# A change to a kernel

A Trainium2 kernel in raw Bass. Each change is traced through the code before it is run; then its result is given, and at the end why.

## The inputs

From the reference program:

~~~python
kernel_name = 'mk_seq_preln_d2_jaxref_r8_4c46e1'
~~~

The reference program's inputs, by name, type and shape:

~~~text
L0_attn_x: float32 [4, 1024, 128]
L0_attn_ln1_g: float32 [128]
L0_attn_ln1_b: float32 [128]
L0_attn_ln2_g: float32 [128]
L0_attn_ln2_b: float32 [128]
L0_attn_rms_in_w: float32 [128]
L0_attn_Wq: float32 [128, 128]
L0_attn_Wk: float32 [128, 128]
L0_attn_Wv: float32 [128, 256]
L0_attn_conv_q_w: float32 [128, 4]
L0_attn_conv_k_w: float32 [128, 4]
L0_attn_conv_v_w: float32 [256, 4]
L0_attn_Wa: float32 [128, 4]
L0_attn_dt_bias: float32 [4]
L0_attn_A_log: float32 [4]
L0_attn_Wb: float32 [128, 4]
L0_attn_Wg: float32 [128, 256]
L0_attn_o_norm_w: float32 [64]
L0_attn_Wo: float32 [256, 128]
L0_attn_W2: float32 [128, 128]
L0_attn_b2: float32 [128]
L0_ffn_gate_w: float32 [128, 8]
L0_ffn_exp_gate: float32 [8, 128, 176]
L0_ffn_exp_up: float32 [8, 128, 176]
L0_ffn_exp_down: float32 [8, 176, 128]
L0_ffn_sh_gate: float32 [2, 128, 176]
L0_ffn_sh_up: float32 [2, 128, 176]
L0_ffn_sh_down: float32 [2, 176, 128]
L1_attn_Wq: float32 [128, 128]
L1_attn_bq: float32 [128]
L1_attn_Wdown: float32 [128, 32]
L1_attn_bdown: float32 [32]
L1_attn_Wup: float32 [32, 256]
L1_attn_bup: float32 [256]
L1_attn_Wout: float32 [128, 128]
L1_attn_bout: float32 [128]
L1_ffn_router_w: float32 [128, 8]
L1_ffn_router_b: float32 [8]
L1_ffn_w1: float32 [8, 128, 512]
L1_ffn_b1: float32 [8, 512]
L1_ffn_w2: float32 [8, 512, 128]
L1_ffn_b2: float32 [8, 128]
L1_ffn_ow1: float32 [128, 512]
L1_ffn_ob1: float32 [512]
L1_ffn_ow2: float32 [512, 128]
L1_ffn_ob2: float32 [128]
~~~

## The kernel

This version passes the check below. Parts that the changes do not touch are left out, as marked.

~~~python
import numpy as np
import concourse.bass as bass
from concourse import mybir
from contextlib import ExitStack
F32 = mybir.dt.float32
I32 = mybir.dt.int32
U32 = mybir.dt.uint32
ALU = mybir.AluOpType
ACT = mybir.ActivationFunctionType
AX = mybir.AxisListType
B, T, D = 4, 1024, 128
P = 128
STEPS = T // P
TILES = B * STEPS
H, KD, VD, TAPS = 4, 32, 64, 4
KEYS, VALS = H * KD, H * VD
CHUNKS = (2 * KEYS + VALS) // P
GATES = VALS + 2 * H
LN_EPS, RMS_EPS = 1e-5, 1e-6
LOWEST_DECAY = -104.0
# ... lines 21 to 26 stand in the diff
def spread(ap, axis, n):
    shape = list(ap.shape)
    return ap.unsqueeze(axis).to_broadcast(shape[:axis] + [n] + shape[axis:])
def named_signals(nc, ctx, layer=""):
    made = {}
    @ctx.callback
    def _():
        nc.clear_and_free_semaphores(list(made.values()))
# ... lines 35 to 40 left out
def delta_rule_layer(nc, ctx0, x_all, const, w, x_loaded, LOADED, psum):
    with ExitStack() as ctx:
        def sb(name, shape, dt=F32):
            return ctx.enter_context(nc.sbuf_tensor(name, shape, dt))
        S = named_signals(nc, ctx)
        xc = sb("xc", [P, B, D])
# ... lines 47 to 52 left out
        stats = sb("stats", [P, B, 6])
        mean_var = sb("mean_var", [P, B, 2])
        var_eps = sb("var_eps", [P, B])
        rstd = sb("rstd", [P, B])
# ... lines 57 to 66 left out
        qk = sb("qk", [P, B, 2 * H, KD])
# ... lines 68 to 83 left out
        prod = conv_acc
# ... lines 85 to 102 left out
        bank = psum
# ... lines 104 to 107 left out
        def wait_apart(engine, semaphore, value):
            engine.wait_ge(semaphore, value)
            engine.sem_inc(S("waited_apart"), 1)
        def mean_and_variance(dve, src, tag, t):
# ... lines 112 to 119 left out
            nc.vector.tensor_scalar(var_eps[:], mean_var[:, :, 1], LN_EPS, None, ALU.add).then_inc(S(tag + "_var"), 1)
# ... lines 121 to 126 left out
        def inverse_root(pool, dst, src, tag, out_tag, t):
            pool.wait_ge(S(tag), t + 1)
            n = src.free_size() if callable(src.free_size) else src.free_size
            nc.gpsimd.tensor_tensor(dst, src, const["minus_half"][:, 0:n], ALU.pow).then_inc(S(out_tag), 1)
# ... lines 131 to 151 left out
                    nc.gpsimd.tensor_tensor(g_masked[:, j], spread(const["after"][:], 1, H),
                                            spread(sm[:, G, j, :], 2, P), ALU.mult).then_inc(S("g_masked"), 1)
# ... lines 154 to 169 left out
                    nc.gpsimd.tensor_copy(inv[:, hh], spread(const["eye"][:], 1, B)).then_inc(S("inv_eye"), 1)
# ... lines 171 to 235 left out
        def _(dve):
            dve.sem_inc(S("pre_gelu"), 1)
            with dve.Fori(0, STEPS) as t:
                nc.vector.tensor_copy(xc[:], x_all[:, bass.ds(t * B, B), :]).then_inc(S("xc"), 1)
# ... lines 240 to 251 left out
                for i in range(TAPS):
                    for c in range(CHUNKS):
                        tap = const["conv_w"][:, c, i:i + 1]
                        src = conv_in[:, c, :, i:i + P]
                        if i == 0:
                            dve.wait_ge(S("conv_in"), CHUNKS * t + c + 1)
                            ins = nc.vector.tensor_scalar(conv_acc[:, c], src, tap, None, ALU.mult)
                        else:
                            dve.wait_ge(S("conv_acc"), TAPS * CHUNKS * t + CHUNKS * (i - 1) + c + 1)
                            ins = nc.vector.scalar_tensor_tensor(conv_acc[:, c], src, tap, conv_acc[:, c], ALU.mult, ALU.add)
                        ins.then_inc(S("conv_acc"), 1)
                dve.wait_ge(S("conv_acc"), TAPS * CHUNKS * (t + 1))
                for j in range(B):
                    dve.wait_ge(S("gate"), B * t + j + 1)
                    ins = nc.vector.tensor_tensor(ab[:, j, :], low[j][:, VALS:GATES], const["dt_bias"][:], ALU.add)
# ... lines 267 to 312 left out
                for hh in range(H):
                    dve.wait_ge(S("kk_ps"), H * t + hh + 1)
                    for j in range(B):
                        ins = nc.vector.scalar_tensor_tensor(a_mat[:, hh, j, :], low[hh][:, j * P:(j + 1) * P], sm[:, NEG_BETA, j, hh:hh + 1],
# ... lines 317 to 344 left out
                for j in range(B):
                    ins = nc.vector.scalar_tensor_tensor(state[:, j], state[:, j], small_exp[:, 2 * B * H + j:2 * B * H + j + 1], update[:, j], ALU.mult, ALU.add)
# ... lines 347 to 368 left out
        def _(pe):
            mm, tr = nc.tensor.matmul, nc.tensor.transpose
            eye = const["eye"]
            with pe.Fori(0, STEPS) as t:
# ... lines 373 to 414 left out
                for hh in range(H):
                    rows = slice(hh * KD, (hh + 1) * KD)
# ... lines 417 to 420 left out
                for hh in range(H):
                    rows = slice(hh * KD, (hh + 1) * KD)
# ... lines 423 to 436 left out
                for l in range(NL):
# ... lines 438 to 448 left out
                    for hh in range(H):
                        pe.wait_ge(S("prod"), H * NL * t + H * l + hh + 1)
# ... lines 451 to 506 left out
                for j in range(B):
                    last = mm(low[0][:, j * P:(j + 1) * P], z2_t[:, j, :], w["w_2"][:], start=True, stop=True)
                last.then_inc(S("w2_ps"), 1)
def inverse_root(nc, pool, S, const, dst, src, n, ready, done, t):
    pool.wait_ge(S(ready), t + 1)
    nc.gpsimd.tensor_tensor(dst, src, const["minus_half"][:, 0:n], ALU.pow).then_inc(S(done), 1)
def token_layers(nc, x_all, y_all, over_all, onehot_all, expert_all, const, w, psum):
    with ExitStack() as ctx:
        def sb(name, shape, dt=F32):
# ... lines 516 to 522 stand in the diff
        mean_var = sb("m_mean_var", [P, B, 2])
        var_eps = sb("m_var_eps", [P, B])
        rstd = sb("m_rstd", [P, B])
        logits = sb("m_logits", [P, B, E])
        top = sb("m_top", [P, B, E])
        top_at = sb("m_top_at", [P, B, E], U32)
        top_at_f = sb("m_top_at_f", [P, B, E])
        pick = sb("m_pick", [P, 3, B, E])
        shifted = sb("m_shifted", [P, B, E])
        exp_l = sb("m_exp_l", [P, B, E])
        kept = sb("m_kept", [P, B, E])
# ... lines 534 to 552 stand in the diff
        prob_sum = sb("m_prob_sum", [P, B, HEADS])
        prob_inv = sb("m_prob_inv", [P, B, HEADS])
# ... lines 555 to 562 stand in the diff
        r_top = sb("m_r_top", [P, B, E])
        r_at = sb("m_r_at", [P, B, E], U32)
# ... lines 565 to 576 stand in the diff
                last = nc.vector.bn_aggr(mean_var[:, j, :], stats[:, j, :])
            last.then_inc(S(tag + "_aggr"), 1)
            dve.wait_ge(S(tag + "_aggr"), t + 1)
# ... lines 580 to 650 stand in the diff
                for j in range(B):
                    last = nc.vector.max(top[:, j, :], logits[:, j, :])
                last.then_inc(S("top"), 1)
                wait_apart(dve, S("top"), t + 1)
                nc.vector.tensor_tensor(shifted[:], logits[:], spread(top[:, :, 0], 2, E), ALU.subtract).then_inc(S("shifted"), 1)
                for j in range(B):
                    last = nc.vector.max_index(top_at[:, j, :], top[:, j, :], logits[:, j, :])
# ... lines 658 to 666 left out
                dve.wait_ge(S("picked"), t + 1)
                dve.wait_ge(S("exp_l"), t + 1)
                nc.vector.tensor_tensor(kept[:], pick[:, 2], exp_l[:], ALU.mult).then_inc(S("kept"), 1)
                dve.wait_ge(S("kept"), t + 1)
                nc.vector.tensor_reduce(kept_sum[:], kept[:], AX.X, ALU.add).then_inc(S("kept_sum"), 1)
                dve.wait_ge(S("kept_sum"), t + 1)
                nc.vector.reciprocal(kept_inv[:], kept_sum[:]).then_inc(S("kept_inv"), 1)
# ... lines 674 to 736 stand in the diff
                for j in range(B):
                    last = nc.vector.max(r_top[:, j, :], r_logits[:, j, :])
                last.then_inc(S("r_top"), 1)
                wait_apart(dve, S("r_top"), t + 1)
                for j in range(B):
                    last = nc.vector.max_index(r_at[:, j, :], r_top[:, j, :], r_logits[:, j, :])
                last.then_inc(S("r_at"), 1)
                wait_apart(dve, S("r_at"), t + 1)
# ... lines 745 to 829 stand in the diff
            return ctx.enter_context(nc.sbuf_tensor(name, shape, dt))
        S = named_signals(nc, ctx, "capacity_")
        bank = psum
        n_slots = E * CAP
        blocks = n_slots // P
        zeros = sb("c_zeros", [P, n_slots // P, D])
        totals = sb("c_totals", [P, E, B, STEPS])
        running = sb("c_running", [P, E, B * STEPS])
        before = sb("c_before", [P, E, B, STEPS])
# ... lines 839 to 844 left out
        rows = sb("c_rows", [P, blocks, D])
        rows_t = sb("c_rows_t", [P, n_slots])
        hidden = sb("c_hidden", [P, 2, 4, CAP])
        y_t = sb("c_y_t", [P, n_slots])
# ... lines 849 to 854 left out
        def _(sp):
# ... lines 856 to 858 left out
            sp.dma_start(rows[:], slots_in.rearrange("(c p) d -> p c d", p=P)).then_inc(S("rows"), 16)
# ... lines 860 to 864 left out
            sp.wait_ge(S("stored"), 16 * STEPS)
# ... lines 866 to 880 left out
        def _(dve):
# ... lines 882 to 893 left out
            nc.vector.tensor_tensor(before[:].rearrange("p e b t -> p (e b t)"), running[:].rearrange("p e n -> p (e n)"),
                                    totals[:].rearrange("p e b t -> p (e b t)"), ALU.subtract).then_inc(S("before"), 1)
# ... lines 896 to 900 left out
            nc.vector.tensor_reduce(rank[:], own[:], AX.X, ALU.add).then_inc(S("rank"), 1)
            dve.wait_ge(S("rank"), 1)
            nc.vector.tensor_scalar(late[:], rank[:], float(CAP), None, ALU.is_gt).then_inc(S("late"), 1)
            nc.vector.scalar_tensor_tensor(slot_f[:, 0], expert_all[:], float(CAP), rank[:], ALU.mult, ALU.add).then_inc(S("slot_raw"), 1)
            dve.wait_ge(S("late"), 1)
            dve.wait_ge(S("slot_raw"), 1)
            nc.vector.scalar_tensor_tensor(slot_f[:, 1], late[:], float(4 * E * T), slot_f[:, 0], ALU.mult, ALU.add).then_inc(S("slot_f"), 1)
# ... lines 908 to 912 left out
            for n in range(3):
                cols = min(4, blocks - 4 * n) * P
                dve.wait_ge(S("rows_t_ps"), n + 1)
                nc.vector.tensor_copy(rows_t[:, 512 * n:512 * n + cols], bank[5 + n][:, 0:cols]).then_inc(S("rows_t"), 1)
# ... lines 917 to 925 left out
        def _(act):
            for e in range(E):
                for c in range(4):
# ... lines 929 to 931 left out
                    nc.scalar.activation(hidden[:, e % 2, c, :], bank[1 + c][:, 0:CAP], ACT.Relu, bias=const["b1"][:, e, c:c + 1]).then_inc(S("c_hidden"), 1)
                act.wait_ge(S("c_y_ps"), e + 1)
                nc.scalar.activation(y_t[:, e * CAP:(e + 1) * CAP], bank[5 + e % 2][:, 0:CAP], ACT.Identity, bias=const["e_b2"][:, e:e + 1]).then_inc(S("c_y"), 1)
        @block.tensor
        def _(pe):
            mm, tr = nc.tensor.matmul, nc.tensor.transpose
            eye = const["eye"]
            seen = onehot_all[:].rearrange("p n e -> p (n e)")
            mm(bank[0][:, 0:TILES * E], const["up_to"][:], seen, start=True, stop=True).then_inc(S("count_ps"), 1)
            mm(bank[1][:, 0:TILES * E], const["ones"][:], seen, start=True, stop=True).then_inc(S("count_ps"), 1)
            pe.wait_ge(S("rows"), 16)
# ... lines 943 to 948 left out
            for e in range(E):
                for c in range(4):
                    if e >= 1:
                        pe.wait_ge(S("c_hidden"), 4 * (e - 1) + c + 1)
                    mm(bank[1 + c][:, 0:CAP], w["w1"][:, e, c * P:(c + 1) * P], rows_t[:, e * CAP:(e + 1) * CAP], start=True, stop=True).then_inc(S("c_hidden_ps"), 1)
# ... lines 954 to 963 left out
                    last.then_inc(S("y_rows_ps"), 1)
def build(nc, a, out):
    with ExitStack() as ctx:
        def sb(name, shape, dt=F32):
            return ctx.enter_context(nc.sbuf_tensor(name, shape, dt))
        signal = named_signals(nc, ctx)
        psum = [ctx.enter_context(nc.psum_tensor(f"bank{i}", [P, 512], F32)) for i in range(8)]
# ... lines 971 to 978 stand in the diff
        for name in ("eye", "after", "up_to", "own_head", "q_scale", "ones", "minus_half"):
            load(const, name, list(a[name].shape), a[name])
        load(const, "merge_low", [P, P], a["merge_low"], I32)
        load(const, "merge", [P, len(LEVELS), P], a["merge"], I32)
        for name, src in (("ln1_g", "L0_attn_ln1_g"), ("ln1_b", "L0_attn_ln1_b"), ("b2", "L0_attn_b2")):
            load(const, name, [P, D], row(a[src], D))
        for name, src in (("rms_in_w", "L0_attn_rms_in_w"), ("ln2_g", "L0_attn_ln2_g"), ("ln2_b", "L0_attn_ln2_b"), ("o_norm_w", "o_norm_w2")):
            load(const, name, [P, 1], a[src].rearrange("(p a) -> p a", a=1))
# ... lines 987 to 998 left out
        with nc.Block() as block:
            @block.sync
            def _(sp):
                for n, (dst, src) in enumerate(loads):
                    sp.dma_start(dst, src).then_inc(x_loaded, 16)
                for t in range(STEPS):
                    sp.dma_start(x_all[:, t * B:(t + 1) * B, :], x_dram[t]).then_inc(x_loaded, 16)
                sp.wait_ge(x_loaded, 16 * (len(loads) + STEPS))
            @block.scalar
            def _(act):
                act.wait_ge(x_loaded, 16 * (len(loads) + STEPS))
                nc.scalar.activation(exp_a[:], const["a_log"][:], ACT.Exp).then_inc(signal("exp_a"), 1)
# ... lines 1011 to 1019 left out
        w["down"] = sb("down_sb", [P, CHUNKS_F, D])
# ... lines 1021 to 1030 left out
        for name, src, n in (("bq", "bq", D), ("bup", "bup", 2 * D), ("bout", "L1_attn_bout", D), ("router_b", "L1_ffn_router_b", E), ("ob2", "L1_ffn_ob2", D)):
# ... lines 1032 to 1035 left out
        y_all = sb("y_all", [P, TILES, D])
        over_all = sb("over_all", [P, TILES, D])
        onehot_all = sb("onehot_all", [P, TILES, E])
        expert_all = sb("expert_all", [P, TILES])
        with nc.Block() as block:
            @block.sync
            def _(sp):
                for dst, src in loads:
                    sp.dma_start(dst, src).then_inc(signal("token_layers_loaded"), 16)
# ... lines 1045 to 1054 left out
        with nc.Block() as block:
            @block.sync
            def _(sp):
                for dst, src in loads:
                    sp.dma_start(dst, src).then_inc(signal("experts_loaded"), 16)
# ... lines 1060 to 1117 left out
~~~

## The check

Each version is built for the chip and then run in the instruction-level simulator with its race detector on. The run must end, and the outputs must be finite and agree with the reference within bounds. A version can fail by a data race, a semaphore race, a deadlock, NaN or inf, wrong values, a read of memory that it has not written, or a refusal by the build. The simulator fills memory that was never written with NaN and refuses most reads of bytes that still belong to an earlier tile.

## Change 1, to the kernel above

~~~diff
--- before.py
+++ after.py
@@ -21,6 +21,7 @@
 E, F, NETS = 8, 176, 10
 CHUNKS_F = -(-NETS * F // P)
 GROUPS = -(-CHUNKS_F // 4)
+NETBANKS = 3
 HEADS, HD, LATENT = 16, 8, 32
 FF, CAP = 512, 160
 LEVELS = (2, 4, 8, 16, 32, 64)
@@ -516,7 +517,6 @@
             return ctx.enter_context(nc.sbuf_tensor(name, shape, dt))
         S = named_signals(nc, ctx, "tokens_")
         bank = psum
-        xc = sb("m_xc", [P, B, D])
         y = sb("m_y", [P, B, D])
         y_t = sb("m_y_t", [P, B, P])
         stats = sb("m_stats", [P, B, 6])
@@ -534,19 +534,20 @@
         kept_sum = sb("m_kept_sum", [P, B])
         kept_inv = sb("m_kept_inv", [P, B])
         weight = sb("m_weight", [P, B, E])
-        act_gate = sb("m_act_gate", [P, 4, F])
+        act_gate = sb("m_act_gate", [P, NETBANKS, F])
         hidden = sb("m_hidden", [P, 2, NETS * F])
         hidden_t = sb("m_hidden_t", [P, 2, 4, P])
-        x2 = sb("m_x2", [P, B, D])
         z = sb("m_z", [P, B, D])
         z_t = sb("m_z_t", [P, B, P])
         latent = sb("m_latent", [LATENT, B * P])
         qk = sb("m_qk", [P, B, 2, 2, D // 2])
+        v_new = sb("m_v_new", [P, B, HD, HEADS])
         v = sb("m_v", [P, B, HD, HEADS])
         by_cos = sb("m_by_cos", [P, B * 2, 2, D // 2])
         by_sin = sb("m_by_sin", [P, B * 2, 2, D // 2])
         turned = sb("m_turned", [P, B * 2, HEADS, HD])
-        prod = sb("m_prod", [P, 2, HEADS, HEADS, HD])
+        qk_prod = sb("m_qk_prod", [P, 2, HEADS, HEADS, HD])
+        pv_prod = sb("m_pv_prod", [P, HEADS, HD, HEADS])
         score = sb("m_score", [P, B, HEADS, HEADS])
         score_max = sb("m_score_max", [P, B, HEADS])
         probs = sb("m_probs", [P, B, HEADS, HEADS])
@@ -555,8 +556,7 @@
         mixed = sb("m_mixed", [P, B, HEADS, HD])
         att_out = sb("m_att_out", [P, B, D])
         att_out_t = sb("m_att_out_t", [P, B, P])
-        x2_bias = sb("m_x2_bias", [P, B, D])
-        x3 = sb("m_x3", [P, B, D])
+        y3 = sb("m_y3", [P, B, D])
         y3_t = sb("m_y3_t", [P, B, P])
         over_h = sb("m_over_h", [P, 4, B * P])
         r_logits = sb("m_r_logits", [P, B, E])
@@ -565,12 +565,23 @@
         block = ctx.enter_context(nc.Block())
         flat = lambda ap: ap.rearrange("p b n -> p (b n)")
         tiles = lambda t: bass.ds(t * B, B)
+        tile_of = lambda t, j: x_all[:, bass.ds(t * B + j, 1), :].rearrange("p a d -> p (a d)")
+        net_bank = lambda n: bank[1 + n % NETBANKS]
         def wait_apart(engine, semaphore, value):
             engine.wait_ge(semaphore, value)
             engine.sem_inc(S("waited_apart"), 1)
+        def all_steps(engine, body):
+            body(0, None, None, None)
+            body(1, 0, None, None)
+            body(2, 1, 0, None)
+            with engine.Fori(2, STEPS - 1) as t:
+                body(t + 1, t, t - 1, t - 2)
+            body(None, STEPS - 1, STEPS - 2, STEPS - 3)
+            body(None, None, STEPS - 1, STEPS - 2)
+            body(None, None, None, STEPS - 1)
         def layernorm(dve, dst, src, tag, t):
             for j in range(B):
-                last = nc.vector.bn_stats(stats[:, j, :], src[:, j, :])
+                last = nc.vector.bn_stats(stats[:, j, :], src(j))
             last.then_inc(S(tag + "_stats"), 1)
             wait_apart(dve, S(tag + "_stats"), t + 1)
             for j in range(B):
@@ -580,71 +591,86 @@
             nc.vector.tensor_scalar(var_eps[:], mean_var[:, :, 1], LN_EPS, None, ALU.add).then_inc(S(tag + "_var"), 1)
             dve.wait_ge(S(tag + "_rstd"), t + 1)
             for j in range(B):
-                last = nc.vector.tensor_scalar(dst(j), src[:, j, :], mean_var[:, j, 0:1], rstd[:, j:j + 1],
+                last = nc.vector.tensor_scalar(dst[:, j, :], src(j), mean_var[:, j, 0:1], rstd[:, j:j + 1],
                                                ALU.subtract, ALU.mult)
             last.then_inc(S(tag), 1)
         @block.gpsimd
         def _(pool):
-            with pool.Fori(0, STEPS) as t:
-                inverse_root(nc, pool, S, const, rstd[:], var_eps[:], B, "ln3_var", "ln3_rstd", t)
-                inverse_root(nc, pool, S, const, rstd[:], var_eps[:], B, "ln4_var", "ln4_rstd", t)
-                pool.wait_ge(S("x2"), t + 1)
-                nc.gpsimd.tensor_tensor(x2_bias[:], x2[:], spread(const["bout"][:], 1, B), ALU.add).then_inc(S("x2_bias"), 1)
-                pool.wait_ge(S("qkv"), 3 * (t + 1))
-                parts = qk[:].rearrange("p b q s n -> p (b q s) n")
-                nc.gpsimd.tensor_tensor(by_cos[:].rearrange("p b s n -> p (b s) n"), parts,
-                                        const["cos"][:, bass.ds(t, 1), :].to_broadcast([P, B * 4, D // 2]), ALU.mult).then_inc(S("by_cos"), 1)
-                nc.gpsimd.tensor_tensor(by_sin[:].rearrange("p b s n -> p (b s) n"), parts,
-                                        const["sin"][:, bass.ds(t, 1), :].to_broadcast([P, B * 4, D // 2]), ALU.mult).then_inc(S("by_sin"), 1)
-                pool.wait_ge(S("by_cos"), t + 1)
-                pool.wait_ge(S("by_sin"), t + 1)
-                quads = lambda ap: ap.rearrange("p b (h d) -> p b h d", h=HEADS)
-                nc.gpsimd.tensor_tensor(turned[:, :, :, 0:HD // 2], quads(by_cos[:, :, 0, :]), quads(by_sin[:, :, 1, :]), ALU.subtract).then_inc(S("turned"), 1)
-                nc.gpsimd.tensor_tensor(turned[:, :, :, HD // 2:], quads(by_sin[:, :, 0, :]), quads(by_cos[:, :, 1, :]), ALU.add).then_inc(S("turned"), 1)
-                pool.wait_ge(S("turned"), 2 * (t + 1))
-                for j in range(B):
-                    pool.wait_ge(S("prod_free"), B * t + j + 1)
-                    nc.gpsimd.tensor_tensor(prod[:, j % 2], spread(turned[:, 2 * j], 2, HEADS), spread(turned[:, 2 * j + 1], 1, HEADS), ALU.mult).then_inc(S("qk_prod"), 1)
-                inverse_root(nc, pool, S, const, rstd[:], var_eps[:], B, "ln5_var", "ln5_rstd", t)
-                wait_apart(pool, S("ln5"), t + 1)
-                nc.gpsimd.tensor_copy(y_all[:, tiles(t), :], y[:]).then_inc(S("y_kept"), 1)
+            def body(head, nets, scores, output):
+                if scores is not None:
+                    t = scores
+                    inverse_root(nc, pool, S, const, rstd[:], var_eps[:], B, "ln4_var", "ln4_rstd", t)
+                    pool.wait_ge(S("ln4"), t + 1)
+                    nc.gpsimd.tensor_tensor(x_all[:, tiles(t), :], x_all[:, tiles(t), :], spread(const["bout"][:], 1, B), ALU.add).then_inc(S("x2_bias"), 1)
+                if head is not None:
+                    inverse_root(nc, pool, S, const, rstd[:], var_eps[:], B, "ln3_var", "ln3_rstd", head)
+                if scores is not None:
+                    pool.wait_ge(S("qkv"), 3 * (t + 1))
+                    parts = qk[:].rearrange("p b q s n -> p (b q s) n")
+                    nc.gpsimd.tensor_tensor(by_cos[:].rearrange("p b s n -> p (b s) n"), parts,
+                                            const["cos"][:, bass.ds(t, 1), :].to_broadcast([P, B * 4, D // 2]), ALU.mult).then_inc(S("by_cos"), 1)
+                    nc.gpsimd.tensor_tensor(by_sin[:].rearrange("p b s n -> p (b s) n"), parts,
+                                            const["sin"][:, bass.ds(t, 1), :].to_broadcast([P, B * 4, D // 2]), ALU.mult).then_inc(S("by_sin"), 1)
+                    pool.wait_ge(S("by_cos"), t + 1)
+                    pool.wait_ge(S("by_sin"), t + 1)
+                    quads = lambda ap: ap.rearrange("p b (h d) -> p b h d", h=HEADS)
+                    nc.gpsimd.tensor_tensor(turned[:, :, :, 0:HD // 2], quads(by_cos[:, :, 0, :]), quads(by_sin[:, :, 1, :]), ALU.subtract).then_inc(S("turned"), 1)
+                    nc.gpsimd.tensor_tensor(turned[:, :, :, HD // 2:], quads(by_sin[:, :, 0, :]), quads(by_cos[:, :, 1, :]), ALU.add).then_inc(S("turned"), 1)
+                    pool.wait_ge(S("turned"), 2 * (t + 1))
+                for j in range(B):
+                    if scores is not None:
+                        pool.wait_ge(S("score"), B * t + j + 1)
+                        nc.gpsimd.tensor_tensor(qk_prod[:, j % 2], spread(turned[:, 2 * j], 2, HEADS), spread(turned[:, 2 * j + 1], 1, HEADS), ALU.mult).then_inc(S("qk_prod"), 1)
+                    if j == 1 and output is not None:
+                        inverse_root(nc, pool, S, const, rstd[:], var_eps[:], B, "ln5_var", "ln5_rstd", output)
+                        wait_apart(pool, S("ln5"), output + 1)
+                        nc.gpsimd.tensor_copy(y_all[:, tiles(output), :], y3[:]).then_inc(S("y_kept"), 1)
+                if scores is not None:
+                    if output is not None:
+                        wait_apart(pool, S("mixed"), B * (output + 1))
+                    nc.gpsimd.tensor_copy(v[:], v_new[:]).then_inc(S("v"), 1)
+            all_steps(pool, body)
         @block.scalar
         def _(act):
-            with act.Fori(0, STEPS) as t:
-                act.wait_ge(S("y_t_ps"), t + 1)
-                nc.scalar.activation(flat(y_t[:]), bank[0][:], ACT.Copy).then_inc(S("y_t"), 1)
-                act.wait_ge(S("shifted"), t + 1)
-                nc.scalar.activation(exp_l[:], shifted[:], ACT.Exp).then_inc(S("exp_l"), 1)
+            def turned_copy(dst, src, ready, done, t):
+                act.wait_ge(S(ready), t + 1)
+                nc.scalar.activation(flat(dst[:]), src[:], ACT.Copy).then_inc(S(done), 1)
+            def body(head, nets, scores, output):
                 for j in range(B + 1):
-                    for e in range(NETS if j < B else 0):
-                        n = j * NETS + e
-                        act.wait_ge(S("gate_up_ps"), B * NETS * t + n + 1)
-                        nc.scalar.activation(act_gate[:, n % 4], bank[1 + n % 4][:, 0:F], ACT.Silu).then_inc(S("act_gate"), 1)
-                    for g in range(1, GROUPS if j else 0, 2):
-                        act.wait_ge(S("hidden_t_ps"), GROUPS * (B * t + j - 1) + g + 1)
-                        n_chunks = min(4, CHUNKS_F - 4 * g)
-                        nc.scalar.activation(flat(hidden_t[:, g % 2, 0:n_chunks, :]), bank[5 + g % 2][:, 0:n_chunks * P], ACT.Copy).then_inc(S("hidden_t_act"), 1)
-                act.wait_ge(S("z_t_ps"), t + 1)
-                nc.scalar.activation(flat(z_t[:]), bank[0][:], ACT.Copy).then_inc(S("z_t"), 1)
-                act.wait_ge(S("latent_ps"), t + 1)
-                nc.scalar.activation(latent[:], bank[2][0:LATENT, :], ACT.Identity, bias=const["bdown"][:]).then_inc(S("latent"), 1)
-                act.wait_ge(S("centred"), t + 1)
-                nc.scalar.activation(probs[:], score[:], ACT.Exp, scale=float(HD) ** -0.5).then_inc(S("probs"), 1)
-                act.wait_ge(S("att_out_t_ps"), t + 1)
-                nc.scalar.activation(flat(att_out_t[:]), bank[5][:], ACT.Copy).then_inc(S("att_out_t"), 1)
-                act.wait_ge(S("y3_t_ps"), t + 1)
-                nc.scalar.activation(flat(y3_t[:]), bank[0][:], ACT.Copy).then_inc(S("y3_t"), 1)
-                for c in range(4):
-                    act.wait_ge(S("over_h_ps"), 4 * t + c + 1)
-                    nc.scalar.activation(over_h[:, c, :], bank[1 + c][:], ACT.Relu, bias=const["ob1"][:, c:c + 1]).then_inc(S("over_h"), 1)
+                    for e in range(NETS):
+                        if j < B and nets is not None:
+                            n = j * NETS + e
+                            act.wait_ge(S("gate_up_ps"), B * NETS * nets + n + 1)
+                            nc.scalar.activation(act_gate[:, n % NETBANKS], net_bank(n)[:, 0:F], ACT.Silu).then_inc(S("act_gate"), 1)
+                        if scores is not None and (j, e) == (0, 3):
+                            turned_copy(z_t, bank[0], "z_t_ps", "z_t", scores)
+                        if scores is not None and (j, e) == (0, 7):
+                            act.wait_ge(S("latent_ps"), scores + 1)
+                            nc.scalar.activation(latent[:], bank[7][0:LATENT, :], ACT.Identity, bias=const["bdown"][:]).then_inc(S("latent"), 1)
+                        if output is not None and (j, e) == (2, 2):
+                            turned_copy(att_out_t, bank[7], "att_out_t_ps", "att_out_t", output)
+                        if output is not None and (j, e) == (3, 3):
+                            turned_copy(y3_t, bank[0], "y3_t_ps", "y3_t", output)
+                    if j == B and head is not None:
+                        turned_copy(y_t, bank[7], "y_t_ps", "y_t", head)
+                    for g in range(GROUPS):
+                        if j and nets is not None:
+                            act.wait_ge(S("hidden_t_ps"), GROUPS * (B * nets + j - 1) + g + 1)
+                            n_chunks = min(4, CHUNKS_F - 4 * g)
+                            nc.scalar.activation(flat(hidden_t[:, g % 2, 0:n_chunks, :]), bank[4 + g % 2][:, 0:n_chunks * P], ACT.Copy).then_inc(S("hidden_t"), 1)
+                        if j == B and output is not None:
+                            act.wait_ge(S("over_h_ps"), 4 * output + g + 1)
+                            nc.scalar.activation(over_h[:, g, :], bank[7 if g == 3 else 0][:], ACT.Relu, bias=const["ob1"][:, g:g + 1]).then_inc(S("over_h"), 1)
+                if head is not None:
+                    act.wait_ge(S("shifted"), head + 1)
+                    nc.scalar.activation(exp_l[:], shifted[:], ACT.Exp).then_inc(S("exp_l"), 1)
+                if scores is not None:
+                    act.wait_ge(S("centred"), scores + 1)
+                    nc.scalar.activation(probs[:], score[:], ACT.Exp, scale=float(HD) ** -0.5).then_inc(S("probs"), 1)
+            all_steps(act, body)
         @block.vector
         def _(dve):
-            dve.sem_inc(S("hidden"), 4)
-            dve.sem_inc(S("prod_free"), 2)
-            with dve.Fori(0, STEPS) as t:
-                nc.vector.tensor_copy(xc[:], x_all[:, tiles(t), :]).then_inc(S("m_xc"), 1)
-                dve.wait_ge(S("m_xc"), t + 1)
-                layernorm(dve, lambda j: y[:, j, :], xc, "ln3", t)
+            def route(t):
                 dve.wait_ge(S("logits_ps"), t + 1)
                 nc.vector.tensor_copy(logits[:].rearrange("p b e -> p (b e)"), bank[7][:, 0:B * E]).then_inc(S("logits"), 1)
                 wait_apart(dve, S("logits"), t + 1)
@@ -674,63 +700,50 @@
                 dve.wait_ge(S("kept_inv"), t + 1)
                 nc.vector.tensor_tensor(weight[:], kept[:], spread(kept_inv[:], 2, E), ALU.mult).then_inc(S("weight"), 1)
                 dve.wait_ge(S("weight"), t + 1)
-                for j in range(B + 1):
-                    for e in range(NETS if j < B else 0):
-                        n = j * NETS + e
-                        dve.wait_ge(S("act_gate"), B * NETS * t + n + 1)
-                        out = hidden[:, j % 2, e * F:(e + 1) * F]
-                        up = bank[1 + n % 4][:, F:2 * F]
-                        if e < E:
-                            ins = nc.vector.scalar_tensor_tensor(out, up, weight[:, j, e:e + 1], act_gate[:, n % 4], ALU.mult, ALU.mult)
-                        else:
-                            ins = nc.vector.tensor_tensor(out, up, act_gate[:, n % 4], ALU.mult)
-                        ins.then_inc(S("hidden"), 1)
-                    for g in range(0, GROUPS if j else 0, 2):
-                        dve.wait_ge(S("hidden_t_ps"), GROUPS * (B * t + j - 1) + g + 1)
-                        n_chunks = min(4, CHUNKS_F - 4 * g)
-                        nc.vector.tensor_copy(flat(hidden_t[:, g % 2, 0:n_chunks, :]), bank[5 + g % 2][:, 0:n_chunks * P]).then_inc(S("hidden_t_dve"), 1)
-                dve.wait_ge(S("mixture_ps"), B * (t + 1))
-                nc.vector.tensor_tensor(flat(x2[:]), bank[7][:], flat(xc[:]), ALU.add).then_inc(S("x2"), 1)
-                dve.wait_ge(S("x2"), t + 1)
-                layernorm(dve, lambda j: z[:, j, :], x2, "ln4", t)
+            def values_times_probs(t, j):
+                if j == 0:
+                    dve.wait_ge(S("probs"), t + 1)
+                    dve.wait_ge(S("v"), t + 1)
+                    nc.vector.tensor_reduce(prob_sum[:], probs[:], AX.X, ALU.add).then_inc(S("prob_sum"), 1)
+                else:
+                    dve.wait_ge(S("mixed"), B * t + j)
+                nc.vector.tensor_tensor(pv_prod[:], spread(probs[:, j], 2, HD), spread(v[:, j], 1, HEADS), ALU.mult).then_inc(S("pv_prod"), 1)
+            def mix(t, j):
+                dve.wait_ge(S("pv_prod"), B * t + j + 1)
+                nc.vector.tensor_reduce(mixed[:, j], pv_prod[:], AX.X, ALU.add).then_inc(S("mixed"), 1)
+                if j == B - 1:
+                    dve.wait_ge(S("prob_sum"), t + 1)
+                    nc.vector.reciprocal(prob_inv[:], prob_sum[:]).then_inc(S("prob_inv"), 1)
+                    dve.wait_ge(S("prob_inv"), t + 1)
+                    dve.wait_ge(S("mixed"), B * (t + 1))
+                    nc.vector.tensor_tensor(att_out[:].rearrange("p b (h d) -> p (b h) d", h=HEADS), mixed[:].rearrange("p b h d -> p (b h) d"),
+                                            spread(prob_inv[:].rearrange("p b h -> p (b h)"), 2, HD), ALU.mult).then_inc(S("att_out"), 1)
+            def add_q_bias(t):
                 dve.wait_ge(S("q_ps"), t + 1)
-                nc.vector.tensor_tensor(qk[:, :, 0].rearrange("p b s n -> p b (s n)"), bank[1][:].rearrange("p (b n) -> p b n", b=B),
+                nc.vector.tensor_tensor(qk[:, :, 0].rearrange("p b s n -> p b (s n)"), bank[0][:].rearrange("p (b n) -> p b n", b=B),
                                         spread(const["bq"][:], 1, B), ALU.add).then_inc(S("qkv"), 1)
+            def add_kv_bias(t):
                 for n in range(2):
                     dve.wait_ge(S("kv_ps"), 2 * t + n + 1)
-                    src = bank[3 + n][:].rearrange("p (b n) -> p b n", b=2)
+                    src = bank[0 if n else 7][:].rearrange("p (b n) -> p b n", b=2)
                     nc.vector.tensor_tensor(qk[:, 2 * n:2 * n + 2, 1].rearrange("p b s n -> p b (s n)"), src[:, :, 0:D], spread(const["bup"][:, 0:D], 1, 2), ALU.add)
-                    nc.vector.tensor_tensor(v[:, 2 * n:2 * n + 2].rearrange("p b d h -> p b (d h)"), src[:, :, D:2 * D], spread(const["bup"][:, D:2 * D], 1, 2), ALU.add).then_inc(S("qkv"), 1)
-                for j in range(B):
-                    dve.wait_ge(S("qk_prod"), B * t + j + 1)
-                    nc.vector.tensor_reduce(score[:, j], prod[:, j % 2], AX.X, ALU.add).then_inc(S("prod_free" if j < 2 else "score"), 1)
-                dve.wait_ge(S("score"), 2 * (t + 1))
+                    nc.vector.tensor_tensor(v_new[:, 2 * n:2 * n + 2].rearrange("p b d h -> p b (d h)"), src[:, :, D:2 * D], spread(const["bup"][:, D:2 * D], 1, 2), ALU.add).then_inc(S("qkv"), 1)
+            def sum_score(t, j):
+                dve.wait_ge(S("qk_prod"), B * t + j + 1)
+                nc.vector.tensor_reduce(score[:, j], qk_prod[:, j % 2], AX.X, ALU.add).then_inc(S("score"), 1)
+            def centre(t):
+                dve.wait_ge(S("score"), B * (t + 1) + 2)
                 nc.vector.tensor_reduce(score_max[:], score[:], AX.X, ALU.max).then_inc(S("score_max"), 1)
                 dve.wait_ge(S("score_max"), t + 1)
                 merged = lambda ap: ap.rearrange("p b h g -> p (b h) g")
                 nc.vector.tensor_tensor(merged(score[:]), merged(score[:]), spread(score_max[:].rearrange("p b h -> p (b h)"), 2, HEADS), ALU.subtract).then_inc(S("centred"), 1)
-                dve.wait_ge(S("probs"), t + 1)
-                nc.vector.tensor_reduce(prob_sum[:], probs[:], AX.X, ALU.add).then_inc(S("prob_sum"), 1)
-                dve.wait_ge(S("prob_sum"), t + 1)
-                nc.vector.reciprocal(prob_inv[:], prob_sum[:]).then_inc(S("prob_inv"), 1)
-                for j in range(B):
-                    if j >= 2:
-                        dve.wait_ge(S("mixed"), B * t + j - 1)
-                    nc.vector.tensor_tensor(prod[:, j % 2].rearrange("p h g d -> p h (g d)").rearrange("p h (d g) -> p h d g", d=HD),
-                                            spread(probs[:, j], 2, HD), spread(v[:, j], 1, HEADS), ALU.mult).then_inc(S("pv_prod"), 1)
-                    dve.wait_ge(S("pv_prod"), B * t + j + 1)
-                    nc.vector.tensor_reduce(mixed[:, j], prod[:, j % 2].rearrange("p h g d -> p h (g d)").rearrange("p h (d g) -> p h d g", d=HD),
-                                            AX.X, ALU.add).then_inc(S("mixed"), 1)
-                dve.wait_ge(S("mixed"), B * (t + 1))
-                nc.vector.tensor_tensor(att_out[:].rearrange("p b (h d) -> p (b h) d", h=HEADS), mixed[:].rearrange("p b h d -> p (b h) d"),
-                                        spread(prob_inv[:].rearrange("p b h -> p (b h)"), 2, HD), ALU.mult).then_inc(S("att_out"), 1)
-                dve.sem_inc(S("prod_free"), 2)
+            def third_norm(t):
                 dve.wait_ge(S("x2_bias"), t + 1)
                 dve.wait_ge(S("wout_ps"), t + 1)
-                nc.vector.tensor_tensor(flat(x3[:]), bank[6][:], flat(x2_bias[:]), ALU.add).then_inc(S("x3"), 1)
+                nc.vector.tensor_tensor(x_all[:, tiles(t), :], bank[0][:].rearrange("p (b n) -> p b n", b=B), x_all[:, tiles(t), :], ALU.add).then_inc(S("x3"), 1)
                 wait_apart(dve, S("x3"), t + 1)
-                nc.vector.tensor_copy(x_all[:, tiles(t), :], x3[:]).then_inc(S("x3_kept"), 1)
-                layernorm(dve, lambda j: y[:, j, :], x3, "ln5", t)
+                layernorm(dve, y3, lambda j: tile_of(t, j), "ln5", t)
+            def choose(t):
                 dve.wait_ge(S("r_logits_ps"), t + 1)
                 nc.vector.tensor_tensor(r_logits[:], bank[7][:, 0:B * E].rearrange("p (b e) -> p b e", b=B), spread(const["router_b"][:], 1, B), ALU.add).then_inc(S("r_logits"), 1)
                 wait_apart(dve, S("r_logits"), t + 1)
@@ -745,85 +758,144 @@
                 nc.vector.tensor_copy(expert_all[:, tiles(t)], r_at[:, :, 0]).then_inc(S("expert"), 1)
                 dve.wait_ge(S("expert"), t + 1)
                 nc.vector.tensor_tensor(onehot_all[:, tiles(t), :], spread(const["expert_ids"][:], 1, B), spread(expert_all[:, tiles(t)], 2, E), ALU.is_equal).then_inc(S("onehot"), 1)
-                dve.wait_ge(S("over_ps"), t + 1)
-                nc.vector.tensor_tensor(over_all[:, tiles(t), :], bank[5][:].rearrange("p (b n) -> p b n", b=B), spread(const["ob2"][:], 1, B), ALU.add).then_inc(S("over"), 1)
+            def body(head, nets, scores, output):
+                if scores is not None:
+                    wait_apart(dve, S("x2"), scores + 1)
+                    layernorm(dve, z, lambda j: tile_of(scores, j), "ln4", scores)
+                for j in range(B + 1):
+                    for e in range(NETS):
+                        if nets is not None and j < B:
+                            n = j * NETS + e
+                            dve.wait_ge(S("act_gate"), B * NETS * nets + n + 1)
+                            out = hidden[:, j % 2, e * F:(e + 1) * F]
+                            up = net_bank(n)[:, F:2 * F]
+                            if e < E:
+                                ins = nc.vector.scalar_tensor_tensor(out, up, weight[:, j, e:e + 1], act_gate[:, n % NETBANKS], ALU.mult, ALU.mult)
+                            else:
+                                ins = nc.vector.tensor_tensor(out, up, act_gate[:, n % NETBANKS], ALU.mult)
+                            ins.then_inc(S("hidden"), 1)
+                        if output is not None and j < 2 and e in (1, 6):
+                            values_times_probs(output, 2 * j + e // 5)
+                        if output is not None and j < 2 and e in (3, 9):
+                            mix(output, 2 * j + e // 5)
+                        if scores is not None and (j, e) == (0, 8):
+                            add_q_bias(scores)
+                        if scores is not None and (j, e) == (1, 4):
+                            add_kv_bias(scores)
+                        if output is not None and (j, e) == (2, 5):
+                            third_norm(output)
+                        if scores is not None and (j, e) in ((2, 8), (3, 2), (3, 6)):
+                            sum_score(scores, {8: 0, 2: 1, 6: 2}[e])
+                        if output is not None and (j, e) == (3, 8):
+                            choose(output)
+                        if head is not None and (j, e) == (2, 1):
+                            layernorm(dve, y, lambda j: tile_of(head, j), "ln3", head)
+                if head is not None:
+                    route(head)
+                if nets is not None:
+                    dve.wait_ge(S("mixture_ps"), B * (nets + 1))
+                    nc.vector.tensor_tensor(x_all[:, tiles(nets), :], bank[6][:].rearrange("p (b n) -> p b n", b=B), x_all[:, tiles(nets), :], ALU.add).then_inc(S("x2"), 1)
+                if scores is not None:
+                    sum_score(scores, 3)
+                    centre(scores)
+                if output is not None:
+                    dve.wait_ge(S("over_ps"), output + 1)
+                    nc.vector.tensor_tensor(over_all[:, tiles(output), :], bank[0][:].rearrange("p (b n) -> p b n", b=B), spread(const["ob2"][:], 1, B), ALU.add).then_inc(S("over"), 1)
+            dve.sem_inc(S("hidden"), NETBANKS)
+            dve.sem_inc(S("score"), 2)
+            all_steps(dve, body)
         @block.tensor
         def _(pe):
             mm, tr = nc.tensor.matmul, nc.tensor.transpose
             eye = const["eye"]
-            with pe.Fori(0, STEPS) as t:
-                pe.wait_ge(S("ln3"), t + 1)
-                for j in range(B):
-                    last = tr(bank[0][:, j * P:(j + 1) * P], y[:, j, :], eye[:])
-                last.then_inc(S("y_t_ps"), 1)
-                pe.wait_ge(S("y_t"), t + 1)
-                for j in range(B):
-                    last = mm(bank[7][:, j * E:(j + 1) * E], y_t[:, j, :], w["gate_w"][:], start=True, stop=True)
-                last.then_inc(S("logits_ps"), 1)
-                pe.wait_ge(S("logits"), t + 1)
+            def turn(dst, src, ready, done, t):
+                pe.wait_ge(S(ready), t + 1)
+                for j in range(B):
+                    last = tr(dst[:, j * P:(j + 1) * P], src[:, j, :], eye[:])
+                last.then_inc(S(done), 1)
+            def times(dst, src_t, weights, width, ready, done, t):
+                pe.wait_ge(S(ready), t + 1)
+                for j in range(B):
+                    last = mm(dst[:, j * width:(j + 1) * width], src_t[:, j, :], weights[:], start=True, stop=True)
+                last.then_inc(S(done), 1)
+            def keys_and_values(t):
+                pe.wait_ge(S("latent"), t + 1)
+                for n in range(2):
+                    if n:
+                        pe.wait_ge(S("qkv"), 3 * t + 1)
+                    for jj in range(2):
+                        j = 2 * n + jj
+                        last = mm(bank[0 if n else 7][:, jj * 2 * D:(jj + 1) * 2 * D], latent[:, j * P:(j + 1) * P], w["wup"][:], start=True, stop=True)
+                    last.then_inc(S("kv_ps"), 1)
+            def overflow_hidden(t, c):
+                mm(bank[7 if c == 3 else 0][:], w["ow1"][:, c * P:(c + 1) * P], flat(y3_t[:]), start=True, stop=True).then_inc(S("over_h_ps"), 1)
+            def down(nets, i, g):
+                pe.wait_ge(S("hidden_t"), GROUPS * (B * nets + i) + g + 1)
+                for c in range(4 * g, min(4 * g + 4, CHUNKS_F)):
+                    rows = min(P, NETS * F - c * P)
+                    last = mm(bank[6][:, i * P:(i + 1) * P], hidden_t[0:rows, g % 2, c % 4, :], w["down"][0:rows, c, :], start=c == 0, stop=c == CHUNKS_F - 1)
+                return last
+            def body(head, nets, scores, output):
                 for j in range(B + 1):
                     for e in range(NETS):
-                        n = j * NETS + e
-                        if j < B:
-                            pe.wait_ge(S("hidden"), B * NETS * t + n + 1)
-                            mm(bank[1 + n % 4][:, 0:2 * F], y_t[:, j, :], w["gate_up"][:, e, :], start=True, stop=True).then_inc(S("gate_up_ps"), 1)
-                    if j == 0:
-                        continue
-                    i = j - 1
-                    pe.wait_ge(S("hidden"), B * NETS * t + NETS * j + 4)
-                    def down(g):
-                        tag = "hidden_t_act" if g % 2 else "hidden_t_dve"
-                        pe.wait_ge(S(tag), (GROUPS // 2) * (B * t + i) + g // 2 + 1)
-                        for c in range(4 * g, min(4 * g + 4, CHUNKS_F)):
-                            rows = min(P, NETS * F - c * P)
-                            last = mm(bank[7][:, i * P:(i + 1) * P], hidden_t[0:rows, g % 2, c % 4, :], w["down"][0:rows, c, :], start=c == 0, stop=c == CHUNKS_F - 1)
-                        return last
-                    for g in range(GROUPS):
-                        for c in range(4 * g, min(4 * g + 4, CHUNKS_F)):
-                            cols = min(P, NETS * F - c * P)
-                            last = tr(bank[5 + g % 2][0:cols, c % 4 * P:(c % 4 + 1) * P], hidden[:, i % 2, c * P:c * P + cols], eye[:])
-                        last.then_inc(S("hidden_t_ps"), 1)
-                        if g > 0:
-                            down(g - 1)
-                    down(GROUPS - 1).then_inc(S("mixture_ps"), 1)
-                pe.wait_ge(S("ln4"), t + 1)
-                for j in range(B):
-                    last = tr(bank[0][:, j * P:(j + 1) * P], z[:, j, :], eye[:])
-                last.then_inc(S("z_t_ps"), 1)
-                pe.wait_ge(S("z_t"), t + 1)
-                mm(bank[2][0:LATENT, :], w["wdown"][:], flat(z_t[:]), start=True, stop=True).then_inc(S("latent_ps"), 1)
-                for j in range(B):
-                    last = mm(bank[1][:, j * P:(j + 1) * P], z_t[:, j, :], w["wq"][:], start=True, stop=True)
-                last.then_inc(S("q_ps"), 1)
-                pe.wait_ge(S("latent"), t + 1)
-                for n in range(2):
-                    for jj in range(2):
-                        j = 2 * n + jj
-                        last = mm(bank[3 + n][:, jj * 2 * D:(jj + 1) * 2 * D], latent[:, j * P:(j + 1) * P], w["wup"][:], start=True, stop=True)
-                    last.then_inc(S("kv_ps"), 1)
-                pe.wait_ge(S("att_out"), t + 1)
-                for j in range(B):
-                    last = tr(bank[5][:, j * P:(j + 1) * P], att_out[:, j, :], eye[:])
-                last.then_inc(S("att_out_t_ps"), 1)
-                pe.wait_ge(S("att_out_t"), t + 1)
-                for j in range(B):
-                    last = mm(bank[6][:, j * P:(j + 1) * P], att_out_t[:, j, :], w["wout"][:], start=True, stop=True)
-                last.then_inc(S("wout_ps"), 1)
-                pe.wait_ge(S("ln5"), t + 1)
-                for j in range(B):
-                    last = tr(bank[0][:, j * P:(j + 1) * P], y[:, j, :], eye[:])
-                last.then_inc(S("y3_t_ps"), 1)
-                pe.wait_ge(S("y3_t"), t + 1)
-                for j in range(B):
-                    last = mm(bank[7][:, j * E:(j + 1) * E], y3_t[:, j, :], w["router_w"][:], start=True, stop=True)
-                last.then_inc(S("r_logits_ps"), 1)
-                for c in range(4):
-                    mm(bank[1 + c][:], w["ow1"][:, c * P:(c + 1) * P], flat(y3_t[:]), start=True, stop=True).then_inc(S("over_h_ps"), 1)
-                pe.wait_ge(S("over_h"), 4 * (t + 1))
-                for j in range(B):
-                    for c in range(4):
-                        last = mm(bank[5][:, j * P:(j + 1) * P], over_h[:, c, j * P:(j + 1) * P], w["ow2"][:, c, :], start=c == 0, stop=c == 3)
-                last.then_inc(S("over_ps"), 1)
+                        if nets is not None and j < B:
+                            n = j * NETS + e
+                            pe.wait_ge(S("hidden"), B * NETS * nets + n + 1)
+                            mm(net_bank(n)[:, 0:2 * F], y_t[:, j, :], w["gate_up"][:, e, :], start=True, stop=True).then_inc(S("gate_up_ps"), 1)
+                        if scores is not None and (j, e) == (0, 3):
+                            turn(bank[0], z, "ln4", "z_t_ps", scores)
+                        if scores is not None and (j, e) == (0, 6):
+                            pe.wait_ge(S("z_t"), scores + 1)
+                            mm(bank[7][0:LATENT, :], w["wdown"][:], flat(z_t[:]), start=True, stop=True).then_inc(S("latent_ps"), 1)
+                            times(bank[0], z_t, w["wq"], D, "z_t", "q_ps", scores)
+                        if scores is not None and (j, e) == (1, 2):
+                            keys_and_values(scores)
+                        if output is not None and (j, e) == (2, 1):
+                            if scores is not None:
+                                pe.wait_ge(S("qkv"), 3 * (scores + 1))
+                            turn(bank[7], att_out, "att_out", "att_out_t_ps", output)
+                        if output is not None and (j, e) == (2, 4):
+                            times(bank[0], att_out_t, w["wout"], D, "att_out_t", "wout_ps", output)
+                        if output is not None and (j, e) == (3, 2):
+                            turn(bank[0], y3, "ln5", "y3_t_ps", output)
+                        if output is not None and (j, e) == (3, 6):
+                            times(bank[7], y3_t, w["router_w"], E, "y3_t", "r_logits_ps", output)
+                        if output is not None and (j, e) == (3, 9):
+                            overflow_hidden(output, 0)
+                    if j == B and head is not None:
+                        if output is not None:
+                            pe.wait_ge(S("r_logits"), output + 1)
+                        turn(bank[7], y, "ln3", "y_t_ps", head)
+                    for g in range(GROUPS + 1):
+                        if nets is not None and j:
+                            if g == 0:
+                                pe.wait_ge(S("hidden"), B * NETS * nets + NETS * j + NETBANKS)
+                            if g < GROUPS:
+                                for c in range(4 * g, min(4 * g + 4, CHUNKS_F)):
+                                    cols = min(P, NETS * F - c * P)
+                                    last = tr(bank[4 + g % 2][0:cols, c % 4 * P:(c % 4 + 1) * P], hidden[:, (j - 1) % 2, c * P:c * P + cols], eye[:])
+                                last.then_inc(S("hidden_t_ps"), 1)
+                            if g > 0:
+                                last = down(nets, j - 1, g - 1)
+                                if g == GROUPS:
+                                    last.then_inc(S("mixture_ps"), 1)
+                        if j == B and g == 1 and head is not None:
+                            times(bank[7], y_t, w["gate_w"], E, "y_t", "logits_ps", head)
+                        if j == B and output is not None and 1 <= g <= 3:
+                            pe.wait_ge(S("over_h"), 4 * output + g - (g == 3))
+                            if g == 3:
+                                if head is not None:
+                                    pe.wait_ge(S("logits"), head + 1)
+                                else:
+                                    pe.wait_ge(S("r_logits"), output + 1)
+                            overflow_hidden(output, g)
+                if output is not None:
+                    pe.wait_ge(S("over_h"), 4 * (output + 1))
+                    for j in range(B):
+                        for c in range(4):
+                            last = mm(bank[0][:, j * P:(j + 1) * P], over_h[:, c, j * P:(j + 1) * P], w["ow2"][:, c, :], start=c == 0, stop=c == 3)
+                    last.then_inc(S("over_ps"), 1)
+            all_steps(pe, body)
 def capacity_layer(nc, x_all, y_all, over_all, onehot_all, expert_all, const, w, psum, slots_in, slots_out, out_dram):
     with ExitStack() as ctx:
         def sb(name, shape, dt=F32):
@@ -971,8 +1043,9 @@
         x_all = sb("x_all", [P, TILES, D])
         loads = []
         const, w = {}, {}
-        def load(where, name, shape, src, dt=F32):
-            where[name] = sb(name + "_sb", shape, dt)
+        first_ctx = ctx.enter_context(ExitStack())
+        def load(where, name, shape, src, dt=F32, within=ctx):
+            where[name] = within.enter_context(nc.sbuf_tensor(name + "_sb", shape, dt))
             loads.append((where[name][:], src))
         def row(ap, n):
             return ap.partition_broadcast(P)
~~~

### Trace

1. The hunks, in order.
   - Constants: NETBANKS = 3.
   - Buffers: m_xc, m_x2, m_x2_bias and m_x3 go; m_v_new, m_y3 and m_pv_prod come; prod becomes qk_prod; act_gate has 3 slots.
   - Helpers: tile_of, net_bank (banks 1 to 3), all_steps, and layernorm with a callable src.
   - gpsimd, scalar, vector and tensor bodies: a four-stage pipeline (head, nets, scores, output). Bank 0 and bank 7 carry the miscellaneous products, 4 and 5 the hidden transposes, 6 the mixture. x_all is updated in place.
   - Semaphores: "hidden" is primed with 3 and "score" with 2; "hidden_t" replaces the act/dve pair; "prod_free" goes; "v" is new.
   - build: first_ctx is added, and load gains within=ctx.

2. Pipeline indices. The bodies are (0,-,-,-), (1,0,-,-), (2,1,0,-), then t = 2..6 gives (3,2,1,0) to (7,6,5,4), then (-,7,6,5), (-,-,7,6), (-,-,-,7). Each stage sees 0..7 once, and output is always the previous body's scores.

3. Space. Removed: 4 × 2048 + 704 (act_gate) + 16384. Added: 2048 (v_new) + 2048 (y3) + 16384 + 8192. Net growth is 3392 bytes per partition. The printed token tiles come to about 105 KB, the three [P,32,128] tensors to 49 KB, and the weights and constants by their shapes to roughly 47 KB. That is near 203 KB against about 212,800 bytes; some constants are left out, so the sum is an estimate. first_ctx holds nothing; load still enters ctx.

4. Does the wrap of net_bank break, since 40 % 3 = 1? n = 39 uses bank 1, and the next step's n = 0 also uses bank 1 while waiting only for hidden >= 40·nets + 1, which leaves two products open. But in the body before, the PE ran "pe.wait_ge(S("hidden"), B * NETS * nets + NETS * j + NETBANKS)" with j = 4: 40·nets + 43, all forty done beyond the priming 3. Inside a step n = 3 needs 4, one product finished, so the bank and act_gate slot are free.

5. hidden_t. GROUPS = 4; g = 2 reuses bank 4 and slot 0. The PE at g = 1 runs down(0), which waits for hidden_t + 1, before the g = 2 transposes; ACT copies g = 2 only after those transposes, hence after down(0). Group 3 has chunks of 128 and 96 rows; bank 5's rows 96..127 were written by group 1. hidden slot 0 is rewritten for j = 2 only after gate_up 20, which the PE issues after transposing i = 0. Matmuls complete in program order, as the Trainium skill's TensorE page states.

6. Bank 0 through a steady body.
   - z transpose (0,3): waits ln4, which lies on the DVE queue behind the previous body's "over" read.
   - q (0,6): waits z_t, so ACT has read.
   - kv half 1 (1,2): waits qkv >= 3t + 1, the q read.
   - wout (2,4): behind the qkv >= 3(scores + 1) wait at (2,1).
   - y3 (3,2): waits ln5, after the x3 read.
   - overflow 0 (3,9): after the y3_t wait at (3,6).
   - overflow 1, 2: wait over_h of 4o + 1, 4o + 2.
   - final sum: waits 4(o + 1).

   Each writer follows its last reader.

7. Bank 7: latent (0,6) follows the previous over_h wait or, with no output, ln4, which is behind the logits read. kv half 0 waits latent; att_out turn waits qkv; router follows att_out_t; the y turn waits r_logits. In body (2,1,0,-) that last wait is absent: can the y turn overwrite kv half 0? It waits ln3, which DVE runs at (2,1), after add_kv_bias at (1,4). Logits wait y_t; overflow 3 waits logits or, without head, r_logits. PSUM must be guarded by bank × quadrant, not by address (by bank is the simple version), as the Trainium skill's PSUM page says, and these waits guard bank 7 as a whole.

8. Bank 6: x2 reads it at the body's end; the next down runs at j = 1 behind new hidden products, which follow that read on DVE.

9. x_all in place. x2 is written by DVE and read after wait_apart on x2. The pool adds bout after "pool.wait_ge(S("ln4"), t + 1)", so the ln4 reads are over. third_norm waits x2_bias, then x3 before bn_stats. Different stages touch different tiles.

10. v and v_new. The pool copies v after mixed >= 4(output + 1), so the old products are done. DVE rewrites v_new at (1,4) of the next body; it has waited v >= output + 1 at (0,1), and output there is the copied step. In the first scores body v_new is written before the copy by qkv = 3.

11. Scores. qk_prod j = 0 of step t needs score >= 4t + 1, that is 4t - 1 sums, so slot 0's j = 2 is read. centre waits 4(t + 1) + 2, all sums. ACT reads score for probs; DVE's next write at (2,8) follows its probs wait at (0,1). pv_prod's single buffer is guarded by DVE's waits on "pv_prod" and "mixed".

12. rstd and stats are shared by three norms. The pool order is ln4, ln3, ln5; DVE's is ln4 at the start, ln3 at (2,1), ln5 at (2,5). Does the pool reach ln5 in time? It needs qkv (1,4) and two qk_prod slots already free, so it does. y3's copy to y_all precedes the next ln5_rstd on the pool by a body, with waits between.

13. Deadlock at the tail. PE g = 1 needs hidden_t 0, y_t and over_h 0; ACT supplies y_t, hidden_t 0, over_h 0 in that order. PE g = 2 needs hidden_t 1, then over_h 1; ACT's over_h 1 needs overflow 1, issued at g = 1. PE g = 3 needs hidden_t 2 and logits; DVE's route has its logits_ps from g = 1. exp_l then comes after over_h 3. mixture_ps precedes nothing DVE owes. No cycle appears. With nets absent the same (j, e) slots still run.

14. y_t is overwritten at j = 4 after y_t_ps, which follows every gate_up of nets; weight is rewritten by route after the last product.

15. Weighing. New operands keep the pool on SBUF, and shapes match: pv_prod is [P,16,8,16] from both spreads. The riskiest access is the y turn into bank 7 without an r_logits wait; ln3's place on DVE closes it. The wrap of three banks closes by the + NETBANKS wait. What remains is the unformed space total and the builder's handling of slices with plain integers. The forecast is a pass.

Verdict before the run: it passes the check (chance of passing: 80 in 100).

### Result

The version passed the check.

## Why change 1 passed

A near version deadlocked:

~~~text
DeadlockException: Deadlock detected!
simulate(): machine quiescent with 14 timeline(s) still parked — deadlock:
  Core 0: DVE waits for PE, PE waits for DVE.
  The program has branches, so an instruction said to be still to come may never run.
  Core 0: DVE is stuck at I-5778 (FusedRegOps, just before kernel.py:795): tokens_mixture_ps (Sem158) is 11 and must be >= 12. PE I-4382 (Matmult, kernel.py:836) adds 1 on each pass of its loop, and PE is stuck in that loop at I-4646; 7 more instructions would add to it.
[cut]
~~~

From that version to this one:

~~~diff
--- before.py
+++ after.py
@@ -791,9 +791,9 @@
                         if head is not None and (j, e) == (2, 1):
                             layernorm(dve, y, lambda j: tile_of(head, j), "ln3", head)
+                if head is not None:
+                    route(head)
                 if nets is not None:
                     dve.wait_ge(S("mixture_ps"), B * (nets + 1))
                     nc.vector.tensor_tensor(x_all[:, tiles(nets), :], bank[6][:].rearrange("p (b n) -> p b n", b=B), x_all[:, tiles(nets), :], ALU.add).then_inc(S("x2"), 1)
-                if head is not None:
-                    route(head)
                 if scores is not None:
                     sum_score(scores, 3)
~~~

The version passes because `route(head)` stands before `dve.wait_ge(S("mixture_ps"), B * (nets + 1))` on the Vector queue. The Tensor engine, at j == B and g == 3, runs `pe.wait_ge(S("logits"), head + 1)` before `overflow_hidden(output, 3)`. Only at the following g == GROUPS does `down` carry `last.then_inc(S("mixture_ps"), 1)`. "logits" is incremented early in `route`, by the copy out of bank 7. So the last `mixture_ps` of a body depends on `route` having begun, whenever head and output are both present.

The near version differs only in placing `route(head)` after the mixture wait. There DVE waits for PE's last `down`, and PE waits for "logits", which DVE issues later on the same queue. The message shows this: `tokens_mixture_ps` is 11 and must be >= 12. With nets = 2 the wait is 4·3 = 12, and 11 means only the last tile is missing. That is body (3, 2, 1, 0), the first pass of the loop and the first body with both head and output. The message names the DVE wait and the PE loop; that PE's stuck instruction is the "logits" wait is likely, read from the code. The deciding rule comes from the code: each queue meets its waits in program order.

On a chip. No chip run of this version is shown, and a pass in the simulator leaves that open.

The trace in hindsight. The forecast was right. Step 13 came closest to the deciding place: it listed PE's g = 3 need for "logits" and said "mixture_ps precedes nothing DVE owes". That holds here, but the step did not quote the order that makes it so, `route(head)` before the `mixture_ps` wait. Step 15 named the y turn into bank 7 as the riskiest access; the near version broke elsewhere.

Recounted: net growth of 3392 bytes, the hidden wait 40·nets + 43, 4t - 1 sums, and 96 rows in the last chunk. Step 3's total was an estimate with constants left out; the pass settles it for the build, and also step 15's doubt about plain-integer slices.

To carry over. When a software-pipelined body merges stages on in-order queues, check for each wait whether the awaited increment stands behind another wait that the waiting engine satisfies only later in its own order. Do so for the first body in which all stages are present.
